# A change to a kernel

A Trainium2 kernel in raw Bass. Each change is traced through the code before it is run; then its result is given, and at the end why.

## The inputs

From the reference program:

~~~python
kernel_name = 'mk_seq_preln_d1_jaxref_r4_5b733f'
~~~

The reference program's inputs, by name, type and shape:

~~~text
L0_attn_x: float32 [1, 4096, 256]
L0_attn_w_qkv: float32 [256, 768]
L0_attn_w_out: float32 [256, 256]
L0_ffn_Wg: float32 [8, 256, 256]
L0_ffn_Wu: float32 [8, 256, 256]
L0_ffn_Wd: float32 [8, 256, 256]
L0_ffn_Wr: float32 [256, 8]
L0_ffn_temperature: float32 [1]
~~~

## The kernel

This version passes the check below. Parts that the changes do not touch are left out, as marked.

~~~python
from contextlib import ExitStack
import numpy as np
import concourse.bass as bass
from concourse import mybir
F32 = mybir.dt.float32
F32R = mybir.dt.float32r
F16 = mybir.dt.float16
BF16 = mybir.dt.bfloat16
ALU = mybir.AluOpType
ACT = mybir.ActivationFunctionType
AX = mybir.AxisListType
P = 128
N, D = 4096, 256
B = 512
NB = N // B
NT = B // P
KD = D // P
H, HD = 16, 16
HALF = HD // 2
NP = H // 2
E, I = 8, 256
KI = I // P
UNITS = E * KI
W1 = HD + 1
WV = 3 * W1
SCALE = float(HD ** -0.25)
# ... lines 27 to 30 left out
G_UPPER = 0.5
NTL = N // P
# ... lines 33 to 39 stand in the diff
    shape = list(ap.shape)
    shape[axis] = n
    return ap.broadcast_to(shape)
class Waits:
# ... lines 44 to 46 left out
    def wait_ge(self, sem, count):
        if count > self.seen.get(sem.name, 0):
            self.seen[sem.name] = count
            self.engine.wait_ge(sem, count)
def build(nc, x, xT, w_qkv, w_out, Wg, Wu, Wd, Wr, temperature, tab, out):
# ... lines 52 to 54 left out
    def sem(name):
        return ctx.enter_context(nc.semaphore(name))
    with ctx:
        ident = sb("ident", [P, P])
        ident16 = sb("ident16", [P, P], F16)
        cmask = sb("cmask", [P, P])
# ... lines 61 to 63 left out
        rtemp = sb("rtemp", [P, 1])
# ... lines 65 to 69 left out
        wout_p = [sb(f"wout_{s}", [P, KD, D], F32R) for s in ("hi", "lo")]
        wr_p = [sb(f"wr_{s}", [P, KD, E], F32R) for s in ("hi", "lo")]
# ... lines 72 to 92 left out
        kT = sb("kT", [P, NP, P], F16)
# ... lines 94 to 100 left out
        nat = sb("nat", [P, D])
        mean_w = nat[:, 0:P]
        ox = [sb(f"ox_{s}", [P, KD, P], F32R) for s in ("hi", "lo")]
# ... lines 104 to 106 left out
        xa = sb("xa", [P, NXA, D])
        x2 = [sb(f"x2_{s}", [P, 2, KD, B], F32R) for s in ("hi", "lo")]
        R = {n: sb(f"r_{n}", [P, NT, E])[:, :, :] for n in
             ("th", "inh", "zone", "zone2", "dist", "e1", "fb", "w0", "eq", "c", "s1", "nd", "s2", "fw", "w")}
        Q = {n: sb(f"q_{n}", [P, NT])[:, :] for n in ("ws", "no", "yes", "m", "ix", "m2", "ix2", "w2")}
        wo = sb("wo", [P, 2, NT, E])
        work = sb("work", [P, 4, B])
        hb, stage = work[:, 0:2, :], work[:, 2:4, :]
        h_p = [sb(f"h_{s}", [P, 2, B], F32R) for s in ("hi", "lo")]
        G, U, Y0, Y1, R0, R1, R2, R3 = (
            ctx.enter_context(nc.psum_tensor(n, [P, 512], F32))
            for n in ("gate", "up", "y0", "y1", "front0", "front1", "back0", "back1"))
# ... lines 119 to 126 stand in the diff
        tab_in = [sem(f"landed_tab{i}") for i in range(2)]
        xr_in = [sem(f"landed_xr{i}") for i in range(2)]
        xa_in = [sem(f"landed_xa{i}") for i in range(4)]
        y_out = [sem(f"stored_y{i}") for i in range(4)]
# ... lines 131 to 140 stand in the diff
        (s_xhi, s_qkc, s_v, s_exp, s_qhi, s_khi, s_v1, s_v2, s_kT, s_qT0, s_qT1, s_ahi, s_s1, s_s2, s_ohi, s_th, s_e1, s_fb,
         s_x2hi, s_tanh, s_hhi) = (sem(n) for n in (
             "x_hi", "qk", "v", "exp", "q_hi", "k_hi", "v1", "v2", "kT", "qT0", "qT1", "a_hi", "s1", "s2", "o_hi", "th",
             "e1", "fb", "x2_hi", "tanh", "h_hi"))
        (s_xlo, s_bn, s_mv, s_ve, s_tcos, s_cos, s_rope, s_phi, s_qlo, s_amask, s_o, s_ss, s_den, s_rec, s_norm, s_olo, s_x1,
         s_bn2, s_mv2, s_ve2, s_x2n, s_x2lo, s_g, s_h, s_acc) = (sem(n) for n in (
             "x_lo", "bn", "mv", "ve", "tcos", "cos", "rope", "phi", "q_lo", "masked", "o", "ss", "den", "rec", "norm",
             "o_lo", "x1", "bn2", "mv2", "ve2", "x2n", "x2_lo", "g", "h", "acc"))
        ROUTE = ("inh", "off", "zone", "dist", "zone2", "m", "eq", "w0", "c", "ws", "ix", "no", "s1", "yes", "nd",
                 "w1", "m2", "fbn", "eq2", "c2", "ix2", "s2", "s12", "fw", "w", "w2", "w3", "w4", "wo")
        s_route = sem("router_step")
        s_rstd1, s_sin, s_klo, s_vr, s_v3, s_alo, s_sr, s_s3, s_rstd2, s_hlo = (sem(n) for n in (
# ... lines 153 to 158 stand in the diff
            return min(g + 1, NTL)
# ... lines 160 to 168 stand in the diff
            w = Waits(pe)
            def colmean():
                w.wait_ge(s_ones, 1)
                w.wait_ge(c_wqkv, 16)
                for k in range(KD):
                    pe.matmul(R0[:, :], mean_w[:, :], wq_raw[:, k, 0:2 * D], start=(k == 0), stop=(k == KD - 1))
                for k in range(KD):
                    m = pe.matmul(R1[:, 0:D], mean_w[:, :], wq_raw[:, k, 2 * D:], start=(k == 0), stop=(k == KD - 1))
                m.then_inc(s_colmean, 1)
            def qkv(g):
                if not live(g):
                    return
                w.wait_ge(s_wqkv_lo, KD)
                w.wait_ge(s_xhi, g + 1)
                w.wait_ge(s_xlo, g + 1)
# ... lines 184 to 191 stand in the diff
                        for wi in wis:
                            lhs, first, last = xo[xi][:, g % 2, k, :], n == 0, n == 3 * KD - 1
                            pe.matmul(R0[:, :], lhs, wqkv_p[wi][:, k, 0:2 * D], start=first, stop=last)
                            m = pe.matmul(R1[:, 0:D], lhs, wqkv_p[wi][:, k, 2 * D:], start=first, stop=last)
                            n += 1
                m.then_inc(s_qkv, 1)
            def k_T(g):
# ... lines 199 to 208 left out
            def q_T(g):
                if not live(g):
                    return
# ... lines 212 to 218 stand in the diff
                m.then_inc(s_qT_ps, 1)
            def scores(g, r):
                if not live(g):
                    return
                w.wait_ge(s_kT, g + 1)
# ... lines 224 to 236 stand in the diff
                if not live(g):
                    return
# ... lines 239 to 242 left out
                w.wait_ge(s_amask, 4 * g + 3 + half)
# ... lines 244 to 255 left out
            def state(g):
# ... lines 257 to 266 left out
            def o_T(g):
# ... lines 268 to 271 left out
                for k in range(KD):
                    m = pe.transpose(R3[:, k * P:(k + 1) * P], nat[:, k * P:(k + 1) * P], ident[:, :])
                m.then_inc(s_oT, 1)
            def proj(g):
                if not live(g):
# ... lines 277 to 296 stand in the diff
                    return
                tok = slice(g % NT * P, (g % NT + 1) * P)
# ... lines 299 to 309 stand in the diff
            def three(ps, weights, b, e_, m_):
                n = 0
                for wi, xi in ((0, 0), (1, 0), (0, 1)):
                    for k in range(KD):
                        m = pe.matmul(ps, weights[wi][:, e_, k, m_ * P:(m_ + 1) * P], x2[xi][:, b % 2, k, :],
                                      start=(n == 0), stop=(n == 3 * KD - 1))
                        n += 1
                return m
            def gate(n):
# ... lines 319 to 321 left out
                w.wait_ge(*slab_lo_done(3 * (u // KI)))
                w.wait_ge(s_x2lo, NT * (b + 1))
                w.wait_ge(s_g, n)
                three(G[:, :], wg_p, b, u // KI, u % KI).then_inc(s_gate, 1)
            def up(n):
                if not live_unit(n):
                    return
# ... lines 329 to 334 stand in the diff
                    return
                u = n % UNITS
                w.wait_ge(*slab_lo_done(3 * (u // KI) + 2))
                w.wait_ge(s_hlo, n + 1)
                for t in range(NT):
                    if n % KI == 0 and t % 2 == 0:
                        w.wait_ge(s_acc, NT * (n // KI) - 2 + t)
                    for wi, hi in ((0, 0), (1, 0), (0, 1)):
                        m = pe.matmul(Y[t // 2][:, t % 2 * D:(t % 2 + 1) * D], h_p[hi][:, n % 2, t * P:(t + 1) * P],
                                      wd_p[wi][:, u // KI, u % KI, :],
                                      start=(n % KI == 0 and t % 2 == 0 and (wi, hi) == (0, 0)),
# ... lines 346 to 357 stand in the diff
                w.wait_ge(c_wout, 16)
                act.activation(wout_p[0][:, :, :], wo_raw, ACT.Copy).then_inc(s_wout_hi, 1)
            def wr_hi():
                w.wait_ge(c_wr, 16)
                act.activation(wr_p[0][:, :, :], wr_sb[:, :, :], ACT.Copy).then_inc(s_wr_hi, 1)
            def wqkv_hi(k):
# ... lines 364 to 370 stand in the diff
                act.activation(dst[0][:, e_, :, :], ring[n % NSL], ACT.Copy).then_inc(s_slab_hi, 1)
            def x_hi(g):
                if not live(g):
                    return
                w.wait_ge(xr_in[g % 2], 16 * (g // 2 + 1))
                w.wait_ge(s_qkv, g - 1)
                act.activation(xo[0][:, g % 2, :, :], xr[:, g % 2, :, :], ACT.Copy).then_inc(s_xhi, 1)
            def qk_copy(g):
# ... lines 379 to 384 left out
                act.activation(qk[:, :], R0[:, :], ACT.Copy, scale=rstd1[:, g % 2:g % 2 + 1]).then_inc(s_qkc, 1)
            def v_copy(g):
                if not live(g):
                    return
                w.wait_ge(s_rstd1, g + 1)
                w.wait_ge(s_v3, g)
                w.wait_ge(s_qkv, g + 1)
                act.activation(vs[:, :], R1[:, 0:D], ACT.Copy, scale=rstd1[:, g % 2:g % 2 + 1]).then_inc(s_v, 1)
            def exp(g):
                if not live(g):
                    return
                w.wait_ge(s_mone, 1)
                w.wait_ge(s_rope, g + 1)
                act.activation(rop2[:, :], rop[:, :], ACT.Exp, bias=mone[:, 0:1]).then_inc(s_exp, 1)
            def q_hi(g):
                if not live(g):
                    return
                w.wait_ge(s_qT_ps, g)
                w.wait_ge(s_phi, g + 1)
                act.activation(q_st[:, :, 0:2, :], bcast(qk[:, 0:D].rearrange("p (h d) -> p h d", d=HD), 2, 2),
                               ACT.Copy).then_inc(s_qhi, 1)
            def k_hi(g):
# ... lines 407 to 413 left out
            def v1(g):
# ... lines 415 to 420 left out
            def v2(g):
                if not live(g):
                    return
                w.wait_ge(s_vr, g + 1)
                act.activation(vx[:, g % 2, :, 1, 0:HD], v_h, ACT.Copy).then_inc(s_v2, 1)
            def kT_copy(g):
                if not live(g):
                    return
                w.wait_ge(s_qk, 4 * g)
                w.wait_ge(s_kT_ps, g + 1)
                act.activation(kT[:, :, :], kTp, ACT.Copy).then_inc(s_kT, 1)
            def qT0(g):
# ... lines 433 to 438 left out
            def qT1(g):
# ... lines 440 to 444 left out
                act.activation(qbd[64:P, :, 1, :], qTp[64:P], ACT.Copy).then_inc(s_qT1, 1)
            def a_hi(g, r):
# ... lines 447 to 449 left out
                w.wait_ge(s_amask, 4 * g + r + 1)
                act.activation(a_p[0][:, 4 * r:4 * r + 4, :], am[:, r % 2, :].rearrange("p (h n) -> p h n", h=4),
                               ACT.Copy).then_inc(s_ahi, 1)
            def s1(g):
# ... lines 454 to 458 left out
                act.activation(st_x[:, :, 0, :], st_s[:, :, :], ACT.Copy).then_inc(s_s1, 1)
            def s2(g):
                if not live(g):
                    return
                w.wait_ge(s_sr, g + 1)
                act.activation(st_x[:, :, 1, :], st_r[:, :, :], ACT.Copy).then_inc(s_s2, 1)
            def o_hi(g):
                if not live(g):
                    return
                w.wait_ge(s_proj, g)
                w.wait_ge(s_oT, g + 1)
                act.activation(ox[0][:, :, :], oT, ACT.Copy).then_inc(s_ohi, 1)
            def x2_hi(g):
                if not live(g):
                    return
# ... lines 474 to 487 stand in the diff
                w.wait_ge(s_route, routed(b, "dist"))
                act.activation(R["e1"], R["dist"], ACT.Exp, scale=-1.0 / 0.1).then_inc(s_e1, 1)
            def fb(b):
                if not 0 <= b < NB:
                    return
                w.wait_ge(s_route, routed(b, "dist"))
                act.activation(R["fb"], R["dist"], ACT.Exp, scale=-1.0 / 0.3).then_inc(s_fb, 1)
            def tanh(n):
# ... lines 496 to 500 left out
                act.activation(hb[:, n % 2, :], G[:, :], ACT.Tanh, scale=0.5).then_inc(s_tanh, 1)
            def h_hi(n):
                if not live_unit(n):
                    return
                w.wait_ge(s_down, n - 1)
# ... lines 506 to 529 stand in the diff
                v.memset(mone[:, :], -1.0).then_inc(s_mone, 1)
                w.wait_ge(s_iota_i, 1)
                v.tensor_copy(iota[:, :], iota_i[:, :]).then_inc(s_iota, 1)
                w.wait_ge(s_id, 1)
                v.tensor_copy(ident16[:, :], ident[:, :]).then_inc(s_id16, 1)
# ... lines 535 to 537 left out
            def wout_lo():
                w.wait_ge(s_wout_hi, 1)
                v.tensor_tensor(wout_p[1][:, :, :], wo_raw, wout_p[0][:, :, :].bitcast(F32),
                                ALU.subtract).then_inc(s_wout_lo, 1)
            def wr_lo():
                w.wait_ge(s_wr_hi, 1)
                v.tensor_tensor(wr_p[1][:, :, :], wr_sb[:, :, :], wr_p[0][:, :, :].bitcast(F32),
                                ALU.subtract).then_inc(s_wr_lo, 1)
            def rtemp_first():
                w.wait_ge(c_temp, 16)
                v.reciprocal(rtemp[:, :], temp[:, :]).then_inc(s_rtemp, 1)
            def rtemp_half():
                w.wait_ge(s_rtemp, 1)
                v.tensor_scalar(rtemp[:, :], rtemp[:, :], 0.5, None, ALU.mult).then_inc(s_rtemp2, 1)
            def wc(k):
                w.wait_ge(s_colmean, 1)
                v.tensor_tensor(wq_raw[:, k, 0:2 * D], wq_raw[:, k, 0:2 * D], R0[:, :], ALU.subtract).then_inc(s_wc, 1)
                v.tensor_tensor(wq_raw[:, k, 2 * D:], wq_raw[:, k, 2 * D:], R1[:, 0:D], ALU.subtract).then_inc(s_wc, 1)
            def wqkv_lo(k):
                w.wait_ge(s_wqkv_hi, k + 1)
                v.tensor_tensor(wqkv_p[1][:, k, :], wq_raw[:, k, :], wqkv_p[0][:, k, :].bitcast(F32),
                                ALU.subtract).then_inc(s_wqkv_lo, 1)
# ... lines 560 to 563 left out
            def x_lo(g):
                if not live(g):
                    return
                w.wait_ge(s_xhi, g + 1)
                v.tensor_tensor(xo[1][:, g % 2, :, :], xr[:, g % 2, :, :], xo[0][:, g % 2, :, :].bitcast(F32),
                                ALU.subtract).then_inc(s_xlo, 1)
            def bn(g):
                if not live(g):
                    return
                w.wait_ge(s_mv, g)
                w.wait_ge(xa_in[g % 4], 16 * (g // 4 + 1))
                v.bn_stats(bst[:, :], xa[:, g % NXA, :]).then_inc(s_bn, 1)
            def mean_var(g):
# ... lines 577 to 582 left out
            def var_eps(g):
                if not live(g):
                    return
                w.wait_ge(s_rstd1, g)
                w.wait_ge(s_mv, g + 1)
                v.tensor_scalar(ve[:, :], mv[:, 1:2], EPS, None, ALU.add).then_inc(s_ve, 1)
            def tcos_scale(g):
# ... lines 590 to 594 left out
                v.tensor_scalar(tcos[:, :], tabs[:, g // NT % 2, g % NT, 0:HALF], rstd1[:, g % 2:g % 2 + 1], None, ALU.mult).then_inc(s_tcos, 1)
            def cos(g):
# ... lines 597 to 604 left out
            def rope(g):
# ... lines 606 to 609 left out
                v.scalar_tensor_tensor(out=rop[:, :], in0=rop[:, :], scalar=1.0, in1=rop2[:, :], op0=ALU.add,
                                       op1=ALU.add).then_inc(s_rope, 1)
            def phi(g):
                if not live(g):
                    return
                w.wait_ge(s_exp, g + 1)
                v.scalar_tensor_tensor(out=qk[:, :], in0=rop2[:, :], scalar=1.0, in1=rop[:, :], op0=ALU.min,
                                       op1=ALU.max).then_inc(s_phi, 1)
            def q_lo(g):
                if not live(g):
                    return
                w.wait_ge(s_qhi, g + 1)
                v.tensor_tensor(q_st[:, :, 2:4, :], bcast(qk[:, 0:D].rearrange("p (h d) -> p h d", d=HD), 2, 2),
                                q_st[:, :, 0:2, :], ALU.subtract).then_inc(s_qlo, 1)
            def mask(g, r):
                if not live(g):
                    return
                w.wait_ge(s_mask, 1)
# ... lines 628 to 634 stand in the diff
                    return
                w.wait_ge(s_norm, g)
                w.wait_ge(s_av, 2 * g + half + 1)
                v.tensor_reduce(osb[:, 8 * half:8 * half + 8, :],
                                BK[half][:, 0:8 * WV].rearrange("p (h s d) -> p h d s", s=3, d=W1), AX.X,
                                ALU.add).then_inc(s_o, 1)
            def st_add(g):
# ... lines 642 to 647 left out
                for hh in range(2):
                    rows = slice(64 * hh, 64 * hh + 64)
                    v.scalar_tensor_tensor(out=st_s[rows, :, :], in0=stp[rows, :, hh, :], scalar=ASCALE, in1=st_s[rows, :, :],
                                           op0=ALU.mult, op1=ALU.add).then_inc(s_ss, 1)
            def den_max(g):
                if not live(g):
                    return
                w.wait_ge(s_rec, g)
                w.wait_ge(s_o, 2 * g + 2)
                v.tensor_scalar(den[:, :], osb[:, :, HD], 1.0 / ASCALE, 1e-6, ALU.mult, ALU.max).then_inc(s_den, 1)
            def den_rec(g):
                if not live(g):
                    return
                w.wait_ge(s_den, g + 1)
                v.reciprocal(rec[:, :], den[:, :]).then_inc(s_rec, 1)
            def norm(g):
# ... lines 664 to 668 left out
                v.scalar_tensor_tensor(out=nat[:, :].rearrange("p (h d) -> p h d", d=HD), in0=osb[:, :, 0:HD],
                                       scalar=1.0 / ASCALE, in1=bcast(rec[:, :], 2, HD), op0=ALU.mult,
                                       op1=ALU.mult).then_inc(s_norm, 1)
            def o_lo(g):
                if not live(g):
                    return
                w.wait_ge(s_ohi, g + 1)
                v.tensor_tensor(ox[1][:, :, :], oT, ox[0][:, :, :].bitcast(F32), ALU.subtract).then_inc(s_olo, 1)
            def x1_add(g):
                if not live(g):
# ... lines 679 to 685 stand in the diff
                w.wait_ge(s_mv2, g)
                w.wait_ge(s_x1, g + 1)
                v.bn_stats(bst2[:, :], xa[:, g % NXA, :]).then_inc(s_bn2, 1)
            def mean_var2(g):
# ... lines 690 to 695 left out
            def var_eps2(g):
                if not live(g):
                    return
                w.wait_ge(s_rstd2, g)
                w.wait_ge(s_mv2, g + 1)
                v.tensor_scalar(ve2[:, :], mv2[:, 1:2], EPS, None, ALU.add).then_inc(s_ve2, 1)
            def ln2(g):
# ... lines 703 to 706 left out
                v.tensor_scalar(nat[:, :], xa[:, g % NXA, :], mv2[:, 0:1], rstd2[:, 0:1], ALU.subtract,
                                ALU.mult).then_inc(s_x2n, 1)
            def x2_lo(g):
                if not live(g):
                    return
# ... lines 712 to 718 stand in the diff
                    return
                w.wait_ge(s_iota, 1)
                w.wait_ge(s_th, NT * (b + 1))
                v.tensor_scalar(R["inh"], R["th"], 0.5, 0.5, ALU.mult, ALU.add).then_inc(s_route, 1)
                w.wait_ge(s_route, routed(b, "inh"))
                v.tensor_scalar(R["nd"], R["inh"], G_CENTER, None, ALU.subtract).then_inc(s_route, 1)
                v.tensor_scalar(R["zone"], R["inh"], G_LOWER, None, ALU.is_ge).then_inc(s_route, 1)
# ... lines 726 to 728 left out
            def route_nearest(b):
# ... lines 730 to 735 left out
                v.tensor_reduce(Q["m"], R["dist"], AX.X, ALU.min).then_inc(s_route, 1)
            def route_weight(b):
# ... lines 738 to 740 left out
                v.tensor_tensor(R["eq"], R["dist"], bcast(Q["m"], 2, E), ALU.not_equal).then_inc(s_route, 1)
                w.wait_ge(s_e1, b + 1)
                w.wait_ge(s_route, routed(b, "zone2"))
                v.tensor_tensor(R["w0"], R["e1"], R["zone2"], ALU.mult).then_inc(s_route, 1)
            def route_first(b):
# ... lines 746 to 748 left out
                v.scalar_tensor_tensor(out=R["c"], in0=R["eq"], scalar=99.0, in1=io, op0=ALU.mult,
                                       op1=ALU.add).then_inc(s_route, 1)
# ... lines 751 to 760 left out
                v.tensor_tensor(R["s1"], io, bcast(Q["ix"], 2, E), ALU.is_equal).then_inc(s_route, 1)
# ... lines 762 to 779 left out
            def route_ix2(b):
                if not 0 <= b < NB:
                    return
                w.wait_ge(s_route, routed(b, "c2"))
                v.tensor_reduce(Q["ix2"], R["c"], AX.X, ALU.min).then_inc(s_route, 1)
            def route_s2(b):
# ... lines 786 to 788 left out
                v.tensor_tensor(R["s2"], io, bcast(Q["ix2"], 2, E), ALU.is_equal).then_inc(s_route, 1)
                w.wait_ge(s_route, routed(b, "s2"))
                v.tensor_tensor(R["s1"], R["s1"], R["s2"], ALU.add).then_inc(s_route, 1)
            def route_sum(b):
# ... lines 793 to 798 left out
            def route_out(b):
# ... lines 800 to 802 left out
                v.tensor_reduce(Q["w2"], R["w"], AX.X, ALU.add).then_inc(s_route, 1)
# ... lines 804 to 807 left out
                w.wait_ge(s_acc, NT * E * (b - 1))
                w.wait_ge(s_route, routed(b, "w4"))
                v.tensor_tensor(wo[:, b % 2, :, :], R["w"], bcast(Q["w2"], 2, E), ALU.mult).then_inc(s_route, 1)
            def silu(n):
                if not live_unit(n):
                    return
                w.wait_ge(s_tanh, n + 1)
                v.scalar_tensor_tensor(out=hb[:, n % 2, :], in0=hb[:, n % 2, :], scalar=1.0, in1=G[:, :], op0=ALU.add,
                                       op1=ALU.mult).then_inc(s_g, 1)
            def h_up(n):
                if not live_unit(n):
                    return
                w.wait_ge(s_g, n + 1)
                w.wait_ge(s_up, n + 1)
                v.tensor_tensor(hb[:, n % 2, :], hb[:, n % 2, :], U[:, :], ALU.mult).then_inc(s_h, 1)
            def acc(n, t):
                if not live_unit(n):
                    return
                b, e_ = n // UNITS, n % UNITS // KI
                xs = xa[:, (NT * b + t) % NXA, :]
                w.wait_ge(s_down, n // KI * KI + KI)
                w.wait_ge(s_route, routed(b, "wo"))
                w.wait_ge(s_x2n, NT * b + t + 1)
                w.wait_ge(s_acc, NT * (n // KI) + t - 3)
                v.scalar_tensor_tensor(out=xs, in0=Y[t // 2][:, t % 2 * D:(t % 2 + 1) * D],
# ... lines 833 to 861 stand in the diff
                w.wait_ge(s_id0, 1)
                pool.affine_select(out=ident[:, :], in_=ident[:, :], compare_op=ALU.not_equal, fill=1.0, base=0,
                                   pattern=[[-1, P]], channel_multiplier=1).then_inc(s_id, 1)
                w.wait_ge(s_mask0, 1)
                pool.affine_select(out=cmask[:, :], in_=cmask[:, :], compare_op=ALU.is_ge, fill=0.0, base=0,
                                   pattern=[[1, P]], channel_multiplier=-1).then_inc(s_mask, 1)
                pool.iota(iota_i[:, :], pattern=[[1, E]], base=0, channel_multiplier=0).then_inc(s_iota_i, 1)
            def rstd1_pow(g):
# ... lines 870 to 872 left out
                w.wait_ge(s_v, g - 1)
# ... lines 874 to 878 left out
            def sin(g, half):
# ... lines 880 to 882 left out
                w.wait_ge(tab_in[g // NT % 2], 16 * (g // NT // 2 + 1))
# ... lines 884 to 887 left out
            def k_lo(g):
# ... lines 889 to 892 left out
                pool.tensor_tensor(k_s[:, :, 1::2, :], bcast(qk[:, D:].rearrange("p (h d) -> p h d", d=HD), 2, 2),
                                   k_s[:, :, 0::2, :], ALU.subtract).then_inc(s_klo, 1)
            v_h = vs[:, :].rearrange("p (h d) -> p h d", d=HD)
            def v_rest(g):
                if not live(g):
                    return
                w.wait_ge(s_v1, g + 1)
                pool.tensor_tensor(v_h, v_h, vx[:, g % 2, :, 0, 0:HD], ALU.subtract).then_inc(s_vr, 1)
            def v3(g):
                if not live(g):
                    return
                w.wait_ge(s_v2, g + 1)
                pool.tensor_tensor(vx[:, g % 2, :, 2, 0:HD], v_h, vx[:, g % 2, :, 1, 0:HD], ALU.subtract).then_inc(s_v3, 1)
            def a_lo(g, r):
                if not live(g):
                    return
                w.wait_ge(s_ahi, 4 * g + r + 1)
                pool.tensor_tensor(a_p[1][:, 4 * r:4 * r + 4, :], am[:, r % 2, :].rearrange("p (h n) -> p h n", h=4),
                                   a_p[0][:, 4 * r:4 * r + 4, :], ALU.subtract).then_inc(s_alo, 1)
            def st_rest(g):
                if not live(g):
                    return
                w.wait_ge(s_s3, g)
                w.wait_ge(s_s1, g + 1)
                pool.tensor_tensor(st_r[:, :, :], st_s[:, :, :], st_x[:, :, 0, :], ALU.subtract).then_inc(s_sr, 1)
            def s3(g):
                if not live(g):
                    return
                w.wait_ge(s_s2, g + 1)
                pool.tensor_tensor(st_x[:, :, 2, :], st_r[:, :, :], st_x[:, :, 1, :], ALU.subtract).then_inc(s_s3, 1)
            def rstd2_pow(g):
                if not live(g):
                    return
                w.wait_ge(s_x2n, g)
                w.wait_ge(s_ve2, g + 1)
                pool.tensor_tensor(rstd2[:, :], ve2[:, :], mhalf[:, :], ALU.pow).then_inc(s_rstd2, 1)
            def h_lo(n):
# ... lines 930 to 932 left out
                w.wait_ge(s_hhi, n + 1)
                pool.tensor_tensor(h_p[1][:, n % 2, :], hb[:, n % 2, :], h_p[0][:, n % 2, :].bitcast(F32),
# ... lines 935 to 957 stand in the diff
                if not live(g):
                    return
# ... lines 960 to 962 left out
            def load_tab(b):
                if not 0 <= b < NB:
                    return
                w.wait_ge(s_tcos, NT * (b - 1))
                w.wait_ge(s_sin, 2 * NT * (b - 1))
                sp.dma_start(tabs[:, b % 2, :, :], tab[b * B:(b + 1) * B, :].rearrange("(t p) n -> p t n", p=P)).then_inc(
                    tab_in[b % 2], 16)
# ... lines 970 to 978 stand in the diff
            def store_y(g):
                if not live(g):
                    return
                w.wait_ge(s_acc, NT * E * (g // NT + 1) - NT + g % NT + 1)
                sp.dma_start(out[g * P:(g + 1) * P, :], xa[:, g % NXA, :]).then_inc(y_out[g % 4], 16)
# ... lines 984 to 988 left out
            sp.dma_start(temp[:, :], temperature.rearrange("(a n) -> a n", a=1).broadcast_to([P, 1])).then_inc(c_temp, 16)
            load_xr(1)
# ... lines 991 to 998 stand in the diff
                load_xa(s + 3)
                if s % NT == 0:
                    load_tab(s // NT + 1)
# ... lines 1002 to 1009 left out
def kernel(**inputs):
# ... lines 1011 to 1015 left out
    cos, sin = (f(ang).astype(np.float32) * np.float32(SCALE) for f in (np.cos, np.sin))
# ... lines 1017 to 1034 left out
~~~

## The check

Each version is built for the chip and then run in the instruction-level simulator with its race detector on. The run must end, and the outputs must be finite and agree with the reference within bounds. A version can fail by a data race, a semaphore race, a deadlock, NaN or inf, wrong values, a read of memory that it has not written, or a refusal by the build. The simulator fills memory that was never written with NaN and refuses most reads of bytes that still belong to an earlier tile.

## Change 1, to the kernel above

~~~diff
--- before.py
+++ after.py
@@ -33,7 +33,7 @@
 NXA = 12
 LAG = 5
 SLABS = 3 * E
-NSL = 4
+NSL = 3
 STEPS = NTL + LAG + 1
 def bcast(ap, axis, n):
     ap = ap.unsqueeze(axis)
@@ -119,8 +119,6 @@
         Y, BK = [Y0, Y1], [R2, R3]
         kTp, qTp = (r[:, :].bitcast(F16).rearrange("p (a b) -> p a b", a=NP) for r in (R0, R1))
         oT = R3[:, 0:D].rearrange("p (k n) -> p k n", k=KD)
-        x2T = R1[:, 0:D].rearrange("p (k n) -> p k n", k=KD)
-        logits = R1[:, D:D + E]
         stp = R2[:, 0:NP * 2 * W1].rearrange("p (q h d) -> p q h d", q=NP, h=2)
         io = bcast(iota[:, :], 1, NT)
         c_temp, c_wr, c_wqkv, c_wout = (sem(f"landed_{n}") for n in ("temp", "wr", "wqkv", "wout"))
@@ -131,10 +129,10 @@
         slab_in = [sem(f"landed_slab{i}") for i in range(NSL)]
         (s_ones, s_mhalf, s_mone, s_rtemp, s_rtemp2, s_id0, s_mask0, s_id, s_mask, s_iota_i, s_iota, s_id16, s_zqbd, s_zvx,
          s_onevx, s_zsx, s_zss, s_colmean, s_wc, s_wqkv_hi, s_wqkv_lo, s_wout_hi, s_wout_lo, s_wr_hi, s_wr_lo, s_slab_hi,
-         s_slab_lo0, s_slab_lo1) = (sem(n) for n in (
+         s_slab_lo) = (sem(n) for n in (
              "ones", "mhalf", "mone", "rtemp", "rtemp2", "id0", "mask0", "id", "mask", "iota_i", "iota", "id16", "z_qbd",
              "z_vx", "one_vx", "z_sx", "z_ss", "colmean", "wc", "wqkv_hi", "wqkv_lo", "wout_hi", "wout_lo", "wr_hi", "wr_lo",
-             "slab_hi", "slab_lo_even", "slab_lo_odd"))
+             "slab_hi", "slab_lo"))
         (s_qkv, s_kT_ps, s_qT_ps, s_qk, s_av, s_state, s_oT, s_proj, s_x2T, s_logit, s_gate, s_up, s_down) = (
             sem(n) for n in ("qkv", "k_T", "q_T", "scores", "av", "state", "o_T", "proj", "x2_T", "logit", "gate", "up",
                              "down"))
@@ -153,6 +151,14 @@
             "rstd1", "sin", "k_lo", "vr", "v3", "a_lo", "sr", "s3", "rstd2", "h_lo"))
         def routed(b, step):
             return len(ROUTE) * b + ROUTE.index(step) + 1
+        def score_bank(g, r):
+            return (R2, R3, G, Y1)[r] if g < NT else BK[r % 2]
+        def proj_out(g):
+            return Y0[:, 0:D] if g < NT else R3[:, D:]
+        def x2T(g):
+            return U if g < NT else R1
+        def logits(g):
+            return x2T(g)[:, D:D + E]
         def live(g):
             return 0 <= g < NTL
         def tiles(g):
@@ -160,9 +166,12 @@
         def live_unit(n):
             return 0 <= n < UNITS * NB
         slabs = [(src, dst, e_) for e_ in range(E) for src, dst in ((Wg, wg_p), (Wu, wu_p), (Wd, wd_p))]
-        ring = [xa[:, 8:10, :], xa[:, 10:12, :]] + [stage[:, i, :].rearrange("p (k n) -> p k n", k=KD) for i in range(2)]
+        ring = [xa[:, 10:12, :]] + [stage[:, i, :].rearrange("p (k n) -> p k n", k=KD) for i in range(2)]
+        def slab(s, i):
+            n = 2 * s + i if s < LAG else 2 * LAG + 5 * (s - LAG) + i
+            return n if i < (2 if s < LAG else 5) and n < SLABS else None
         def slab_lo_done(n):
-            return (s_slab_lo1 if n % 2 else s_slab_lo0), n // 2 + 1
+            return s_slab_lo, n + 1
         wq_raw = work[:, 0:3, :].rearrange("p a b -> p (a b)").rearrange("p (k n) -> p k n", k=KD)
         wo_raw = work[:, 3, :].rearrange("p (k n) -> p k n", k=KD)
         def tensor_program(pe):
@@ -184,8 +193,9 @@
                 w.wait_ge(s_kT, g)
                 w.wait_ge(s_qT1, g)
                 w.wait_ge(s_qT0, g)
-                w.wait_ge(s_x2hi, g - 1)
-                w.wait_ge(s_x2lo, g - 1)
+                if g - 2 >= NT:
+                    w.wait_ge(s_x2hi, g - 1)
+                    w.wait_ge(s_x2lo, g - 1)
                 n = 0
                 for k in range(KD):
                     for xi, wis in ((0, (0, 1)), (1, (0,))):
@@ -212,7 +222,8 @@
                 w.wait_ge(s_id16, 1)
                 w.wait_ge(s_qlo, g + 1)
                 w.wait_ge(s_v, g + 1)
-                w.wait_ge(s_th, g - 1)
+                if g - 2 >= NT:
+                    w.wait_ge(s_th, g - 1)
                 for p in range(NP):
                     m = pe.transpose(qTp[:, p, :], q_st[:, 2 * p:2 * p + 2, :, :].rearrange("p h c d -> p (h c d)"),
                                      ident16[:, :])
@@ -224,13 +235,15 @@
                 w.wait_ge(s_qT1, g + 1)
                 w.wait_ge(s_qT0, g + 1)
                 if r >= 2:
-                    w.wait_ge(s_amask, 4 * g + r - 1)
+                    w.wait_ge(s_amask, 4 * g + r - 3 if g < NT else 4 * g + r - 1)
                 elif r:
-                    w.wait_ge(s_x1, g)
+                    w.wait_ge(s_olo, g)
+                    if g > NT:
+                        w.wait_ge(s_x1, g)
                 else:
                     w.wait_ge(s_ss, 2 * g)
                 for j in range(2):
-                    m = pe.matmul(BK[r % 2][:, 2 * P * j:2 * P * (j + 1)], kT[:, 2 * r + j, :],
+                    m = pe.matmul(score_bank(g, r)[:, 2 * P * j:2 * P * (j + 1)], kT[:, 2 * r + j, :],
                                   qbd[:, 2 * r + j, :, :].rearrange("p a b -> p (a b)"), start=True, stop=True)
                 m.then_inc(s_qk, 1)
             def av(g, half):
@@ -277,20 +290,25 @@
                     return
                 w.wait_ge(s_wout_lo, 1)
                 w.wait_ge(s_olo, g + 1)
+                if g < NT:
+                    w.wait_ge(s_x1, g)
                 n = 0
                 for xi, wi in ((0, 0), (0, 1), (1, 0)):
                     for k in range(KD):
-                        m = pe.matmul(R3[:, D:], ox[xi][:, k, :], wout_p[wi][:, k, :], start=(n == 0), stop=(n == 3 * KD - 1))
+                        m = pe.matmul(proj_out(g), ox[xi][:, k, :], wout_p[wi][:, k, :], start=(n == 0), stop=(n == 3 * KD - 1))
                         n += 1
                 m.then_inc(s_proj, 1)
             def x2_T(g):
                 if not live(g):
                     return
-                w.wait_ge(s_qT1, tiles(g + 1))
-                w.wait_ge(s_qT0, tiles(g + 1))
+                if g < NT:
+                    w.wait_ge(s_th, g)
+                else:
+                    w.wait_ge(s_qT1, tiles(g + 1))
+                    w.wait_ge(s_qT0, tiles(g + 1))
                 w.wait_ge(s_x2n, g + 1)
                 for k in range(KD):
-                    m = pe.transpose(R1[:, k * P:(k + 1) * P], nat[:, k * P:(k + 1) * P], ident[:, :])
+                    m = pe.transpose(x2T(g)[:, k * P:(k + 1) * P], nat[:, k * P:(k + 1) * P], ident[:, :])
                 m.then_inc(s_x2T, 1)
             def logit(g):
                 if not live(g):
@@ -299,11 +317,12 @@
                 w.wait_ge(s_wr_lo, 1)
                 w.wait_ge(s_x2lo, g + 1)
                 w.wait_ge(s_th, g)
-                w.wait_ge(s_v, tiles(g + 2))
+                if g >= NT:
+                    w.wait_ge(s_v, tiles(g + 2))
                 n = 0
                 for xi, wi in ((0, 0), (0, 1), (1, 0)):
                     for k in range(KD):
-                        m = pe.matmul(logits, x2[xi][:, g // NT % 2, k, tok], wr_p[wi][:, k, :], start=(n == 0),
+                        m = pe.matmul(logits(g), x2[xi][:, g // NT % 2, k, tok], wr_p[wi][:, k, :], start=(n == 0),
                                       stop=(n == 3 * KD - 1))
                         n += 1
                 m.then_inc(s_logit, 1)
@@ -329,6 +348,7 @@
                 b, u = divmod(n, UNITS)
                 w.wait_ge(*slab_lo_done(3 * (u // KI) + 1))
                 w.wait_ge(s_h, n)
+                w.wait_ge(s_th, NT)
                 three(U[:, :], wu_p, b, u // KI, u % KI).then_inc(s_up, 1)
             def down(n):
                 if not live_unit(n):
@@ -346,12 +366,20 @@
                                       stop=(n % KI == KI - 1 and t % 2 == 1 and hi == 1), skip_group_check=True)
                 m.then_inc(s_down, 1)
             colmean()
-            for s in range(STEPS):
+            for s in range(LAG):
+                a, c, d = s, s - 1, s - 2
+                scores(c, 0); scores(c, 1); scores(c, 2); scores(c, 3); qkv(a); x2_T(d); av(c, 0); logit(d); av(c, 1)
+                state(c); q_T(a); o_T(c); k_T(a); proj(c)
+            x2_T(LAG - 2); scores(LAG - 1, 0); scores(LAG - 1, 1); logit(LAG - 2); scores(LAG - 1, 2); scores(LAG - 1, 3)
+            for s in range(LAG, STEPS):
                 a, c, d, n = s, s - 1, s - 2, NT * (s - LAG)
-                qkv(a); gate(n); av(c, 0); up(n); av(c, 1); down(n - 2)
-                gate(n + 1); state(c); logit(d); up(n + 1); o_T(c); down(n - 1)
+                gate(n); qkv(a); av(c, 0); up(n); av(c, 1); down(n - 2)
+                gate(n + 1); state(c)
+                if s > LAG:
+                    logit(d)
+                up(n + 1); o_T(c); down(n - 1)
                 gate(n + 2); q_T(a); k_T(a); up(n + 2); proj(c); down(n)
-                gate(n + 3); scores(a, 0); scores(a, 1); up(n + 3); x2_T(c); scores(a, 2); scores(a, 3); down(n + 1)
+                gate(n + 3); scores(a, 0); scores(a, 1); up(n + 3); scores(a, 2); scores(a, 3); x2_T(c); down(n + 1)
         def scalar_program(act):
             w = Waits(act)
             def wout_hi():
@@ -364,7 +392,7 @@
                 w.wait_ge(s_wc, 2 * k + 2)
                 act.activation(wqkv_p[0][:, k, :], wq_raw[:, k, :], ACT.Copy).then_inc(s_wqkv_hi, 1)
             def slab_hi(n):
-                if n >= SLABS:
+                if n is None:
                     return
                 _, dst, e_ = slabs[n]
                 w.wait_ge(slab_in[n % NSL], 16 * (n // NSL + 1))
@@ -474,14 +502,14 @@
                 b, t = divmod(g, NT)
                 w.wait_ge(s_up, UNITS * (b - 1))
                 w.wait_ge(s_x2T, g + 1)
-                act.activation(x2[0][:, b % 2, :, t * P:(t + 1) * P], x2T, ACT.Copy).then_inc(s_x2hi, 1)
+                act.activation(x2[0][:, b % 2, :, t * P:(t + 1) * P], x2T(g)[:, 0:D].rearrange("p (k n) -> p k n", k=KD), ACT.Copy).then_inc(s_x2hi, 1)
             def th(g):
                 if not live(g):
                     return
                 w.wait_ge(s_rtemp2, 1)
                 w.wait_ge(s_route, routed(g // NT - 1, "inh"))
                 w.wait_ge(s_logit, g + 1)
-                act.activation(R["th"][:, g % NT, :], logits, ACT.Tanh, scale=rtemp[:, 0:1]).then_inc(s_th, 1)
+                act.activation(R["th"][:, g % NT, :], logits(g), ACT.Tanh, scale=rtemp[:, 0:1]).then_inc(s_th, 1)
             def e1(b):
                 if not 0 <= b < NB:
                     return
@@ -506,24 +534,26 @@
                 w.wait_ge(s_h, n + 1)
                 act.activation(h_p[0][:, n % 2, :], hb[:, n % 2, :], ACT.Copy).then_inc(s_hhi, 1)
             wqkv_hi(0); wqkv_hi(1); x_hi(0)
-            for s in range(STEPS):
+            for s in range(LAG):
+                a, c, d = s, s - 1, s - 2
+                a_hi(c, 0); a_hi(c, 1); slab_hi(slab(s, 0)); a_hi(c, 2); qk_copy(a); v_copy(a); x2_hi(d); a_hi(c, 3); v1(a)
+                if s == 0:
+                    wout_hi(); wr_hi()
+                exp(a); v2(a); q_hi(a); k_hi(a); th(d); s1(c); o_hi(c); qT0(a); qT1(a); s2(c); kT_copy(a); x_hi(a + 1)
+                slab_hi(slab(s, 1))
+            a_hi(LAG - 1, 0); x2_hi(LAG - 2); a_hi(LAG - 1, 1); th(LAG - 2)
+            for s in range(LAG, STEPS):
                 a, c, d, n = s, s - 1, s - 2, NT * (s - LAG)
                 router = (s - LAG) // NT if (s - LAG) % NT == 0 else -1
-                h_hi(n - 1); a_hi(c, 2); a_hi(c, 3); qk_copy(a); v_copy(a); tanh(n); v1(a); slab_hi(4 * s)
-                if s == 0:
-                    wout_hi(); wr_hi()
-                exp(a); h_hi(n); q_hi(a); k_hi(a); tanh(n + 1); th(d); v2(a); slab_hi(4 * s + 1)
-                o_hi(c); s1(c); h_hi(n + 1); x_hi(a + 1); tanh(n + 2); e1(router); fb(router); s2(c); slab_hi(4 * s + 2)
-                kT_copy(a); qT0(a); qT1(a); h_hi(n + 2); tanh(n + 3); a_hi(a, 0); a_hi(a, 1); x2_hi(c); slab_hi(4 * s + 3)
+                h_hi(n - 1); a_hi(c, 2); a_hi(c, 3); tanh(n); qk_copy(a); v_copy(a); v1(a); slab_hi(slab(s, 0))
+                exp(a); h_hi(n); q_hi(a); k_hi(a); tanh(n + 1)
+                if s > LAG:
+                    th(d)
+                v2(a); slab_hi(slab(s, 1)); slab_hi(slab(s, 2))
+                o_hi(c); s1(c); h_hi(n + 1); x_hi(a + 1); tanh(n + 2); e1(router); fb(router); s2(c); slab_hi(slab(s, 3))
+                kT_copy(a); qT0(a); qT1(a); h_hi(n + 2); tanh(n + 3); a_hi(a, 0); a_hi(a, 1); x2_hi(c); slab_hi(slab(s, 4))
         def vector_program(v):
             w = Waits(v)
-            def slab_lo(n):
-                if n >= SLABS:
-                    return
-                _, dst, e_ = slabs[n]
-                w.wait_ge(s_slab_hi, n + 1)
-                v.tensor_tensor(dst[1][:, e_, :, :], ring[n % NSL], dst[0][:, e_, :, :].bitcast(F32),
-                                ALU.subtract).then_inc(s_slab_lo0, 1)
             def setup_first():
                 v.memset(mean_w[:, :], 1.0 / D).then_inc(s_ones, 1)
                 v.memset(mhalf[:, :], -0.5).then_inc(s_mhalf, 1)
@@ -628,7 +658,7 @@
                 w.wait_ge(s_alo, 4 * g + r - 1)
                 w.wait_ge(s_qk, 4 * g + r + 1)
                 v.tensor_tensor(am[:, r % 2, :].rearrange("p (h n) -> p h n", h=4),
-                                BK[r % 2][:, :].rearrange("p (h n) -> p h n", h=4), bcast(cmask[:, :], 1, 4),
+                                score_bank(g, r)[:, :].rearrange("p (h n) -> p h n", h=4), bcast(cmask[:, :], 1, 4),
                                 ALU.mult).then_inc(s_amask, 1)
             def o_sum(g, half):
                 if not live(g):
@@ -679,7 +709,7 @@
                     return
                 w.wait_ge(s_bn, g + 1)
                 w.wait_ge(s_proj, g + 1)
-                v.tensor_tensor(xa[:, g % NXA, :], R3[:, D:], xa[:, g % NXA, :], ALU.add).then_inc(s_x1, 1)
+                v.tensor_tensor(xa[:, g % NXA, :], proj_out(g), xa[:, g % NXA, :], ALU.add).then_inc(s_x1, 1)
             def bn2(g):
                 if not live(g):
                     return
@@ -712,7 +742,7 @@
                 b, t = divmod(g, NT)
                 tok = slice(t * P, (t + 1) * P)
                 w.wait_ge(s_x2hi, g + 1)
-                v.tensor_tensor(x2[1][:, b % 2, :, tok], x2T, x2[0][:, b % 2, :, tok].bitcast(F32),
+                v.tensor_tensor(x2[1][:, b % 2, :, tok], x2T(g)[:, 0:D].rearrange("p (k n) -> p k n", k=KD), x2[0][:, b % 2, :, tok].bitcast(F32),
                                 ALU.subtract).then_inc(s_x2lo, 1)
             def route_zone(b):
                 if not 0 <= b < NB:
@@ -833,29 +863,39 @@
                                        scalar=wo[:, b % 2, t, e_:e_ + 1], in1=xs, op0=ALU.mult, op1=ALU.add).then_inc(s_acc, 1)
             setup_first()
             wc(0); wc(1); wqkv_lo(0); wqkv_lo(1); x_lo(0); bn(0); mean_var(0); var_eps(0); ones_vx(); rtemp_first()
-            for s in range(STEPS):
+            for s in range(LAG):
+                a, c, d = s, s - 1, s - 2
+                x1_add(d); mask(c, 0); bn2(d); mask(c, 1); mean_var2(d); var_eps2(d); tcos_scale(a); mask(c, 2); ln2(d)
+                cos(a); mask(c, 3); x2_lo(d)
+                if s == 0:
+                    rtemp_half(); wout_lo(); wr_lo()
+                o_sum(c, 0); rope(a); o_sum(c, 1); den_max(c); phi(a); den_rec(c); norm(c); q_lo(a); st_add(c); o_lo(c)
+                x_lo(a + 1); bn(a + 1); mean_var(a + 1); var_eps(a + 1)
+            c, d = LAG - 1, LAG - 2
+            x1_add(d); bn2(d); mean_var2(d); var_eps2(d); mask(c, 0); ln2(d); mask(c, 1); x2_lo(d)
+            for s in range(LAG, STEPS):
                 a, c, d, n = s, s - 1, s - 2, NT * (s - LAG)
                 router = (s - LAG) // NT if (s - LAG) % NT == 0 else -1
-                x2_lo(d); acc(n - 4, 0); acc(n - 4, 1); mask(c, 2); mask(c, 3); acc(n - 4, 2); acc(n - 4, 3)
-                tcos_scale(a); cos(a); silu(n); o_sum(c, 0); rope(a); h_up(n)
-                if s == 0:
-                    rtemp_half(); wout_lo(); wr_lo()
+                if s > LAG:
+                    x2_lo(d)
+                acc(n - 4, 0); acc(n - 4, 1); mask(c, 2); mask(c, 3); acc(n - 4, 2); acc(n - 4, 3)
+                tcos_scale(a); silu(n); cos(a); o_sum(c, 0); rope(a); h_up(n)
                 o_sum(c, 1); den_max(c); phi(a); den_rec(c); norm(c)
-                q_lo(a); silu(n + 1); st_add(c); h_up(n + 1); slab_lo(4 * s)
+                q_lo(a); silu(n + 1); st_add(c); h_up(n + 1)
                 o_lo(c); route_zone(router); acc(n - 2, 0); route_nearest(router); acc(n - 2, 1); acc(n - 2, 2)
                 acc(n - 2, 3); silu(n + 2); route_weight(router); x_lo(a + 1); route_first(router); bn(a + 1)
                 mean_var(a + 1); route_second(router); h_up(n + 2); var_eps(a + 1); route_tie(router)
-                x1_add(c); route_ix2(router); bn2(c); mask(a, 0); route_s2(router); mean_var2(c); var_eps2(c)
-                silu(n + 3); route_sum(router); mask(a, 1); ln2(c); h_up(n + 3); route_out(router); slab_lo(4 * s + 2)
+                x1_add(c); route_ix2(router); bn2(c); route_s2(router); mean_var2(c); var_eps2(c); mask(a, 0)
+                silu(n + 3); route_sum(router); ln2(c); mask(a, 1); h_up(n + 3); route_out(router)
         def gpsimd_program(pool):
             w = Waits(pool)
             def slab_lo(n):
-                if n >= SLABS:
+                if n is None:
                     return
                 _, dst, e_ = slabs[n]
                 w.wait_ge(s_slab_hi, n + 1)
                 pool.tensor_tensor(dst[1][:, e_, :, :], ring[n % NSL], dst[0][:, e_, :, :].bitcast(F32),
-                                   ALU.subtract).then_inc(s_slab_lo1, 1)
+                                   ALU.subtract).then_inc(s_slab_lo, 1)
             def setup_first():
                 pool.memset(ident[:, :], 0.0).then_inc(s_id0, 1)
                 pool.memset(cmask[:, :], ASCALE).then_inc(s_mask0, 1)
@@ -935,23 +975,27 @@
                                    ALU.subtract).then_inc(s_hlo, 1)
             setup_first()
             rstd1_pow(0)
-            for s in range(STEPS):
+            for s in range(LAG):
+                a, c, d = s, s - 1, s - 2
+                a_lo(c, 0); rstd2_pow(d); a_lo(c, 1); a_lo(c, 2); sin(a, 1); sin(a, 0); a_lo(c, 3); v_rest(a); k_lo(a)
+                slab_lo(slab(s, 0)); v3(a); st_rest(c); s3(c); rstd1_pow(a + 1); slab_lo(slab(s, 1))
+            rstd2_pow(LAG - 2); a_lo(LAG - 1, 0); a_lo(LAG - 1, 1)
+            for s in range(LAG, STEPS):
                 a, c, n = s, s - 1, NT * (s - LAG)
-                h_lo(n - 1); a_lo(c, 2); a_lo(c, 3); sin(a, 1); sin(a, 0)
-                v_rest(a); h_lo(n); k_lo(a); slab_lo(4 * s + 1)
-                v3(a); st_rest(c); h_lo(n + 1); rstd1_pow(a + 1); s3(c)
-                rstd2_pow(c); h_lo(n + 2); a_lo(a, 0); a_lo(a, 1); slab_lo(4 * s + 3)
+                h_lo(n - 1); a_lo(c, 2); a_lo(c, 3); sin(a, 1); sin(a, 0); slab_lo(slab(s, 0))
+                v_rest(a); h_lo(n); k_lo(a); slab_lo(slab(s, 1))
+                v3(a); slab_lo(slab(s, 2)); st_rest(c); h_lo(n + 1); rstd1_pow(a + 1); s3(c); slab_lo(slab(s, 3))
+                rstd2_pow(c); h_lo(n + 2); a_lo(a, 0); a_lo(a, 1); slab_lo(slab(s, 4))
         def sync_program(sp):
             w = Waits(sp)
             def load_slab(n):
-                if n >= SLABS:
+                if n is None:
                     return
                 src, _, e_ = slabs[n]
                 if n >= NSL:
                     w.wait_ge(*slab_lo_done(n - NSL))
-                elif n == 2:
+                elif n:
                     w.wait_ge(s_wqkv_lo, KD)
-                elif n == 3:
                     w.wait_ge(s_wout_lo, 1)
                 sp.dma_start(ring[n % NSL], src[e_].rearrange("(k p) n -> p k n", p=P)).then_inc(slab_in[n % NSL], 16)
             def load_xr(g):
@@ -970,9 +1014,8 @@
             def load_xa(g):
                 if not live(g):
                     return
-                if 8 <= g < 12:
-                    w.wait_ge(*slab_lo_done(SLABS - 4))
-                    w.wait_ge(*slab_lo_done(SLABS - 3))
+                if 10 <= g < 12:
+                    w.wait_ge(*slab_lo_done(SLABS - NSL))
                 if g >= NXA:
                     w.wait_ge(y_out[g % 4], 16 * ((g - NXA) // 4 + 1))
                 sp.dma_start(xa[:, g % NXA, :], x[g * P:(g + 1) * P, :]).then_inc(xa_in[g % 4], 16)
@@ -991,8 +1034,9 @@
             for g in range(1, 3):
                 load_xa(g)
             for s in range(STEPS):
-                load_slab(4 * s); load_slab(4 * s + 1); load_slab(4 * s + 2); load_slab(4 * s + 3)
                 load_xr(s + 2)
+                for i in range(5):
+                    load_slab(slab(s, i))
                 if (s - LAG) % NT == 0:
                     for t in range(NT):
                         store_y(s - LAG - NT + t)
~~~

### Trace

**Step 1. The diff, in order.**
- `NSL` goes 4 → 3, so the ring, `slab_in` and slot indices follow.
- `x2T` and `logits` become functions: bank U for g < 4, R1 after.
- `s_slab_lo` replaces the even/odd pair, and `slab_lo_done(n)` is `s_slab_lo, n + 1`.
- `score_bank` gives R2, R3, G, Y1 for g < 4. `proj_out` gives Y0 for g < 4.
- `ring` keeps xa[10:12] and the two stage rows. `slab(s, i)` numbers two slabs a step for s < 5, then five.
- Waits change in `qkv`, `q_T`, `scores`, `proj`, `x2_T`, `logit` and `up`.
- Each of the four compute programs gets a loop for s in 0..4, then a main loop from 5. PE, scalar, vector and gpsimd also get a bridge line between them.
- `slab_lo` leaves vector, so gpsimd does every slab.
- Sync: `load_slab` waits change, `load_xa` guards 10..11, and `load_xr` moves ahead of the slabs.

**Step 2. Ring slots and slab order.** Slots: 0 = xa[10:12], 1 = work row 2, 2 = work row 3. Does a load overwrite something live? Rows 2 and 3 hold `wq_raw` and `wo_raw`; slabs 1 and 2 wait `s_wqkv_lo, KD` and `s_wout_lo, 1`, which covers both. For n ≥ 3 the load waits `s_slab_lo` ≥ n − 2, the finished subtraction of slab n − 3 in that slot.

Numbering: s=0 gives 0,1; s=4 gives 8,9; s=5 gives 10..14; s=7 gives 20..23 and then None. Slot 0 is last held by slab 21, and `load_xa(10)` waits `slab_lo_done(21)`, count 22. The lines agree.

**Step 3. Can the slab chain stall?** `load_slab(1)` at s=0 waits `wout_lo`, which needs `wout_hi`, which scalar issues after `slab_hi(0)`. Slab 0 was loaded before slab 1, so that moves. At s=5, load 13 waits slab_lo(10), gpsimd's first slab of that step. At s=7, load 23 waits slab_lo(20), again the first. No loop arises. `s_slab_lo` is incremented by one engine in ascending order, so the count names one slab.

**Step 4. Bank G and bank Y1 as score banks.** scores(g,2) for g < 4 waits `s_amask` ≥ 4g − 1, which is mask(g−1,2); r=3 waits 4g, which is mask(g−1,3). The readers of the preceding contents are covered. Before gate(0) or down(0) touches G or Y1, av(3,1) has made PE wait `s_amask` ≥ 16. No overlap.

**Step 5. Bank Y0 under `proj`.** proj(g) for g < 4 waits `s_x1` ≥ g, so x1_add(g−1) has read Y0. down(0) follows x2_T(3) on PE, which waits on ln2(3), itself behind x1_add(3). R3 no longer holds projections for g < 4, so scores(4,1) needs only `s_olo` ≥ 4, and g=5 adds `s_x1` ≥ 5. Closed.

**Step 6. Bank U.** x2_T(g) waits `s_th` ≥ g, so th(g−1) has read the logits. logit(g) waits `s_x2lo` ≥ g+1, after both x2 readers. up(0) waits `s_th` ≥ 4. Every cross-engine pair on U is ordered, as the Trainium skill's PSUM page requires for one bank and quadrant.

**Step 7. Bank R1 at the changeover.** qkv(6) is the first with g−2 ≥ 4 and waits `s_x2hi`, `s_x2lo` ≥ 5, which is tile 4, the first in R1. q_T(6) waits `s_th` ≥ 5. Correct at the border.

**Step 8. First-loop order, s=4.** c=3, d=2. PE issues scores(3,0..3), qkv(4), x2_T(2). The scores wait only on the preceding step's masks and sums. Vector issues x1_add(2), mask(3,0), bn2(2), mask(3,1), ..., mask(3,2), ln2(2). mask(3,0) needs `s_qk` ≥ 13, and the scores precede x2_T(2) on PE, so PE feeds the mask before it needs ln2. This moves. After the loop `s_qk` = 16 (tiles 0..3) and `s_x2n` = 3 (ln2 of 0..2).

**Step 9. The bridge.** PE:
`x2_T(LAG - 2); scores(LAG - 1, 0); scores(LAG - 1, 1); logit(LAG - 2); ...`
that is, x2_T(3), then scores(4,0). Vector:
`x1_add(d); bn2(d); mean_var2(d); var_eps2(d); mask(c, 0); ln2(d); mask(c, 1); x2_lo(d)` with c=4, d=3.

Does either engine need what the other issues later?
- x2_T(3) takes `w.wait_ge(s_x2n, g + 1)`, so `s_x2n` ≥ 4. The value is 3, and the only increment is in ln2, so ln2(3) must run.
- ln2(3) stands after mask(4,0) on vector.
- mask(4,0) takes `w.wait_ge(s_qk, 4 * g + r + 1)`, so `s_qk` ≥ 17. The value is 16.
- The seventeenth increment is `m.then_inc(s_qk, 1)` of scores(4,0), which stands after x2_T(3) on PE.

PE waits for vector and vector waits for PE. Might PE run the later matmul first? The Trainium skill's TensorE page says only weight loads are pulled ahead and matmuls stay in program order; a blocked wait in the PE stream holds what follows. Vector is strict FIFO. No other call supplies scores(4,0) or ln2(3): both loops were counted in step 8, and tile 4 as `c` in the main loop issues no scores. The cycle is closed, whatever the timing.

**Step 10. Remaining places.** In the main loop PE has scores(a,0), scores(a,1), up, scores(a,2), scores(a,3), x2_T(c), and vector has mask(a,0), ln2(c), mask(a,1). scores(a,0) precedes x2_T(c), and scores(a,3) needs mask(a,1), which vector issues after ln2(c) without needing x2_T(c). That order agrees; only the bridge does not. Scalar's bridge, a_hi(4,0) then x2_hi(3), merely waits on the stuck pair. Lines 703–706 of `ln2` are left out, but no wait there could lift the cycle.

**Step 11. Weighing.** No unordered bank or buffer access was found on the way to the bridge. The stall at x2_T(3) against mask(4,0) is certain on every schedule and comes before any main-loop step. The forecast is that the run stops there without ending.

Verdict before the run: it deadlocks (chance of passing: 3 in 100).

### Result

The version deadlocked.

~~~text
DeadlockException: Deadlock detected!
simulate(): machine quiescent with 20 timeline(s) still parked — deadlock:
  core 0 I-11099: parked on SemWait { wait: SyncWait { sync_type: semaphore, id: 149, ant_name: Some("scores"), wait_mode: sem_ge_imm, wait_value: Some(17), wait_reg: None }, receive_overhead_ns: 7 }
  core 0 I-14843: parked on SemWait { wait: SyncWait { sync_type: semaphore, id: 170, ant_name: Some("a_hi"), wait_mode: sem_ge_imm, wait_value: Some(17), wait_reg: None }, receive_overhead_ns: 35 }
  core 0 I-16139: parked on SemWait { wait: SyncWait { sync_type: semaphore, id: 145, ant_name: Some("slab_lo"), wait_mode: sem_ge_imm, wait_value: Some(11), wait_reg: None }, receive_overhead_ns: 0 }
  core 0 I-679: parked on SemWait { wait: SyncWait { sync_type: semaphore, id: 200, ant_name: Some("x2n"), wait_mode: sem_ge_imm, wait_value: Some(4), wait_reg: None }, receive_overhead_ns: 29 }
[cut]
~~~

## Trying a fix

Step 9 found this fault. The cut message does not name engines, but `scores` at 17 is the wait of mask(4,0) and `x2n` at 4 that of x2_T(3). `a_hi` 17 and `slab_lo` 11, the latter load_slab(13)'s, wait downstream. PE's bridge must issue scores(4,0) before x2_T(3), as its main loop does.

~~~diff
--- before.py
+++ after.py
@@ -371,5 +371,5 @@
                 scores(c, 0); scores(c, 1); scores(c, 2); scores(c, 3); qkv(a); x2_T(d); av(c, 0); logit(d); av(c, 1)
                 state(c); q_T(a); o_T(c); k_T(a); proj(c)
-            x2_T(LAG - 2); scores(LAG - 1, 0); scores(LAG - 1, 1); logit(LAG - 2); scores(LAG - 1, 2); scores(LAG - 1, 3)
+            scores(LAG - 1, 0); x2_T(LAG - 2); scores(LAG - 1, 1); logit(LAG - 2); scores(LAG - 1, 2); scores(LAG - 1, 3)
             for s in range(LAG, STEPS):
                 a, c, d, n = s, s - 1, s - 2, NT * (s - LAG)
~~~

scores(4,0) waits only on first-loop work, such as `s_ss` at 8, and uses R2, while x2_T(3) uses U. It releases mask(4,0), then ln2(3), then x2_T(3). scores(4,1) releases mask(4,1) and x2_lo(3), so logit(3) can follow; scores(4,2) and scores(4,3) find masks 17 and 18. No count changes. The main-loop orders and slab counts retraced without a cycle, but left-out waits and the unrun main loop could still hide a second fault. Chance of passing: 88 in 100.

The patched version passed the check.

The run ended and passed, so the new order breaks the cycle and no further fault of this check showed; the patched version was not run on a chip. The patch cures the fault and adds no wait. It gives up only `x2_T(LAG - 2)` ahead of `scores(LAG - 1, 0)`. Moving `ln2(d)` before `mask(c, 0)` on vector's bridge would also break the printed cycle; no run tested that.

## Why change 1 failed

The rule comes from code and message: a wait blocks everything behind it in its stream. The Trainium skill's TensorE page supports it, since matmuls keep program order. In the starting kernel `scores(a, 0); scores(a, 1)` preceded `x2_T(c)`, which protected these lines. A chip would hang too; no run on one is shown.

The trace in hindsight. The forecast was right, by the right cause, and step 9 decided it.

Step 8 is false where it says "The scores wait only on the preceding step's masks and sums": `scores(3, r)` also waits `s_kT`, `s_qT1` and `s_qT0` ≥ 4, which are scalar copies, and r = 1 waits `s_olo` ≥ 3. Those are issued in the step before, so its conclusion holds.

Step 10 named the left-out lines of `ln2` and did not rest on them. The patched version settles, for the simulator, that steps 2 to 7 hid no failure of this check.

To carry over. When a software-pipelined loop is split and a bridge is written by hand for each engine, list each engine's calls in order with the calls before and after the bridge. For every wait, check that the call it needs does not stand behind another wait that, directly or through further engines, needs a call queued behind the first wait.
